# A change to a kernel

A Trainium2 kernel in Tile for eight cores. Each change is traced through the code before it is run; then its result is given, and at the end why.

## The inputs

From the reference program:

~~~python
kernel_name = 'mk_cond_seq_d2_seqx_r2_caf0f7'
~~~

The reference program's inputs, by name, type and shape, before any split over the cores:

~~~text
x: bfloat16 [16, 512, 512]
cond_2048: bfloat16 [16, 1024]
mask_BxS_ff1: bfloat16 [16, 512]
mask_BxSx1_fk1: bfloat16 [16, 512, 1]
L0_cond_norm_w: bfloat16 [512]
L0_cond_norm_b: bfloat16 [512]
L0_cond_q_w: bfloat16 [512, 512]
L0_cond_q_b: bfloat16 [512]
L0_cond_k_w: bfloat16 [512, 512]
L0_cond_k_b: bfloat16 [512]
L0_cond_v_w: bfloat16 [512, 512]
L0_cond_v_b: bfloat16 [512]
L0_cond_emb_w: bfloat16 [1024, 1024]
L0_cond_emb_b: bfloat16 [1024]
L0_cond_sb_norm_w: bfloat16 [512]
L0_cond_sb_norm_b: bfloat16 [512]
L0_cond_out_w: bfloat16 [512, 512]
L0_cond_out_b: bfloat16 [512]
L1_cond_ln_w: bfloat16 [512]
L1_cond_ln_b: bfloat16 [512]
L1_cond_Wq: bfloat16 [512, 512]
L1_cond_bq: bfloat16 [512]
L1_cond_Wk: bfloat16 [512, 512]
L1_cond_bk: bfloat16 [512]
L1_cond_Wv: bfloat16 [512, 512]
L1_cond_bv: bfloat16 [512]
L1_cond_W_emb: bfloat16 [1024, 1024]
L1_cond_b_emb: bfloat16 [1024]
L1_cond_ln2_w: bfloat16 [512]
L1_cond_ln2_b: bfloat16 [512]
L1_cond_W_out: bfloat16 [512, 512]
L1_cond_b_out: bfloat16 [512]
~~~

## The kernel

This version passes the check below.

~~~python
import numpy as np
import concourse.bass as bass
import concourse.tile as tile
from concourse import mybir
from concourse.libnrt import ArmIdentity, get_dma_mask_from_physical
F32 = mybir.dt.float32
BF = mybir.dt.bfloat16
ALU = mybir.AluOpType
ACTF = mybir.ActivationFunctionType
ENG = mybir.EngineType
AX = mybir.AxisListType
P = 128
T = 512
D = 512
NT = 4
KT = 4
H0, L0D = 16, 32
EPS = 1e-5
NB = 2
CORES = 8
def input_shard_spec():
    a = ("core_a", "core_b", "hbm")
    return {
        "x": (a, None, None),
        "cond_2048": (a, None),
        "mask_BxS_ff1": (a, None),
        "mask_BxSx1_fk1": (a, None, None),
    }
def _phys_of_rank(arm, rank):
    want = arm.logical - arm.logical % 8 + rank
    base = int(arm) - int(arm) % 8
    for k in range(base, base + 8):
        other = ArmIdentity(k, n=128)
        if other.logical == want:
            return other.pa
    raise AssertionError("rank not on this chip")
class Kern:
    def __init__(self, tc, ins, outs):
        self.tc, self.nc, self.ins, self.out = tc, tc.nc, ins, outs[0]
    def load(self):
        nc, ins = self.nc, self.ins
        c = self.const
        self.xs = [c.tile([P, NT, D], BF, name=f"x{b}") for b in range(NB)]
        src = [ins["x"][b].rearrange("(t p) d -> p t d", p=P) for b in range(NB)]
        self.W = {}
        for n in ("L0_cond_q_w", "L0_cond_k_w", "L0_cond_v_w", "L0_cond_out_w",
                  "L1_cond_Wq", "L1_cond_Wk", "L1_cond_Wv", "L1_cond_W_out"):
            self.W[n] = c.tile([P, KT, D], BF, name="w_" + n)
        for n in ("L0_cond_emb_w", "L1_cond_W_emb"):
            self.W[n] = c.tile([P, 8, 2 * D], BF, tag="emb", name="w_" + n)
        def ld(eng, n):
            eng.dma_start(out=self.W[n][:], in_=ins[n].rearrange("(k p) o -> p k o", p=P))
        self.rows = [c.tile([32, P], BF, name="rows0"), c.tile([P, P], BF, name="rows1")]
        self.col = {}
        self.nrows = [0, 0]
        def row(eng, i, key, ap, n):
            at = self.nrows[i]
            eng.dma_start(out=self.rows[i][at : at + n, :], in_=ap)
            self.col[key] = (i, at, n)
            self.nrows[i] += n
        def vec(n):
            return ins[n].rearrange("(k p) -> k p", p=P)
        for t in (0, 2):
            nc.sync.dma_start(out=self.xs[0][:, t : t + 2, :], in_=src[0][:, t : t + 2, :])
        for n in ("L0_cond_norm_w", "L0_cond_norm_b", "L0_cond_q_b", "L0_cond_k_b"):
            row(nc.scalar, 0, n, vec(n), 4)
        ld(nc.sync, "L0_cond_q_w")
        row(nc.gpsimd, 0, "mask0", ins["mask_BxS_ff1"].rearrange("b (t p) -> (b t) p", p=P), 8)
        ld(nc.sync, "L0_cond_k_w")
        ld(nc.sync, "L0_cond_v_w")
        self.brow = {}
        def br(eng, n):
            self.brow[n] = c.tile([P, D], BF, name="br_" + n)
            eng.dma_start(out=self.brow[n][:], in_=ins[n].rearrange("(o d) -> o d", o=1).broadcast_to([P, D]))
        br(nc.scalar, "L0_cond_v_b")
        nc.sync.dma_start(out=self.xs[1][:], in_=src[1])
        def rows_late():
            row(nc.sync, 1, "cond", ins["cond_2048"].rearrange("b (k p) -> (b k) p", p=P), 16)
            for n, k in (("L0_cond_sb_norm_w", 4), ("L0_cond_sb_norm_b", 4), ("L0_cond_emb_b", 8),
                         ("L1_cond_ln_w", 4), ("L1_cond_ln_b", 4), ("L1_cond_bq", 4),
                         ("L1_cond_ln2_w", 4), ("L1_cond_ln2_b", 4), ("L1_cond_b_emb", 8)):
                row(nc.sync, 1, n, vec(n), k)
            row(nc.sync, 1, "mask1", ins["mask_BxSx1_fk1"].rearrange("b (t p) o -> (b t) (p o)", p=P), 8)
        def weights_late():
            ld(nc.sync, "L0_cond_emb_w")
            br(nc.sync, "L0_cond_out_b")
            for n in ("L0_cond_out_w", "L1_cond_Wk", "L1_cond_Wv", "L1_cond_Wq"):
                ld(nc.sync, n)
            br(nc.sync, "L1_cond_bv")
            br(nc.sync, "L1_cond_b_out")
            ld(nc.sync, "L1_cond_W_out")
            ld(nc.sync, "L1_cond_W_emb")
        self.rows_late, self.weights_late = rows_late, weights_late
    def consts(self):
        nc, c = self.nc, self.const
        self.ident = c.tile([P, P], BF, name="ident")
        nc.gpsimd.memset(self.ident[:], 0.0)
        nc.gpsimd.affine_select(out=self.ident[:], in_=self.ident[:], compare_op=ALU.not_equal, fill=1.0,
                                base=0, pattern=[[-1, P]], channel_multiplier=1)
        self.ones = c.tile([1, P], BF, name="ones")
        nc.gpsimd.memset(self.ones[:], 1.0)
        self.mhalf = c.tile([P, 8], F32, name="mhalf")
        nc.gpsimd.memset(self.mhalf[:], -0.5)
        self.att_bd = []
        for i in range(NB):
            t = c.tile([P, 4, 130], BF, name=f"attbd{i}")
            nc.gpsimd.memset(t[:], 0.0)
            nc.gpsimd.memset(t[0:64, :, 128:129], 1.0)
            nc.gpsimd.memset(t[64:128, :, 129:130], 1.0)
            self.att_bd.append(t)
        self.cols = [c.tile([P, P], F32, name=f"cols{i}") for i in range(2)]
    def make_cols(self, i):
        nc, n = self.nc, self.nrows[i]
        pt = self.ps.tile([P, P], BF, tag="g", name=f"pt_rows{i}")
        nc.tensor.transpose(pt[:, :n], self.rows[i][:n, :], self.ident[:n, :n])
        nc.vector.tensor_copy(self.cols[i][:, :n], pt[:, :n])
    def C(self, key, i=None, n=1):
        w, at, cnt = self.col[key]
        if i is None:
            return self.cols[w][:, at : at + cnt]
        return self.cols[w][:, at + i : at + i + n]
    def mask_prep(self, m):
        nc, c = self.nc, self.const
        t = c.tile([P, 8], F32, name="t_" + m)
        nc.vector.tensor_scalar(t[:], self.C(m), -1.0, 1e6, ALU.add, ALU.mult)
        e, w = self.ew[m], self.mw[m]
        nc.scalar.activation(e[:], t[:], ACTF.Exp)
        nc.vector.tensor_tensor(w[:], e[:], self.C(m), ALU.mult)
    def cond_prep(self):
        nc, c = self.nc, self.const
        u = c.tile([P, 16], F32, name="u_c")
        nc.vector.tensor_scalar(u[:], self.C("cond"), 0.5, None, ALU.mult)
        th = c.tile([P, 16], F32, name="th_c")
        nc.scalar.activation(th[:], u[:], ACTF.Tanh)
        nc.vector.scalar_tensor_tensor(self.scT[:], th[:], 1.0, u[:], ALU.add, ALU.mult)
    LAT = 0.17
    INF = 1e9
    def op(self, eng, dur, ready, fn):
        at = ready + self.LAT
        if eng == "T":
            at = max(at, self.tpe)
            self.tpe = at + dur
        else:
            iv = self.busy[eng]
            for a, e in iv:
                if e <= at:
                    continue
                if a - at >= dur:
                    break
                at = max(at, e)
            iv.append((at, at + dur))
            iv.sort()
        self.ops.append((at, len(self.ops), fn))
        return at + dur
    def probe(self, eng, dur, ready):
        at = ready + self.LAT
        for a, e in self.busy[eng]:
            if e <= at:
                continue
            if a - at >= dur:
                break
            at = max(at, e)
        return at + dur
    def take(self, tag):
        pool = self.gslots() if tag == "g" else self.slots[tag]
        i = min(range(len(pool)), key=lambda k: pool[k])
        at = pool[i]
        assert at < self.INF, tag
        pool[i] = self.INF
        return pool, i, at
    def gslots(self):
        if self.att_left == 0 and min(self.slots["sc"]) < min(self.slots["g"]):
            return self.slots["sc"]
        return self.slots["g"]
    def gtile(self, sl, shape, dt, name):
        if sl[0] is self.slots["sc"]:
            return self.tile(self.pss, shape, dt, "sc", name)
        return self.tile(self.ps, shape, dt, "g", name)
    @staticmethod
    def free(slot, at):
        slot[0][slot[1]] = at
    def need(self, *tags):
        for tag in tags:
            while min(self.slots[tag]) >= self.INF:
                yield "t", tag
    def spawn(self, prio, gen):
        self.threads.append([prio, len(self.threads), gen, 0.0, "g", None])
    def advance(self):
        while self.threads:
            best = None
            for th in self.threads:
                prio, n, gen, ready, slot, key = th
                if key is not None and key[0] == "t":
                    ready = min(self.slots[key[1]])
                    if ready >= self.INF:
                        continue
                elif key is not None:
                    if key[1] not in self.done:
                        continue
                    ready = max(ready, self.done[key[1]])
                if slot == "sc":
                    ready = max(ready, sorted(self.slots["sc"])[1])
                elif slot == "g":
                    ready = max(ready, min(self.gslots()))
                k = (0, prio, n) if ready + self.LAT <= self.tpe + 0.02 else (1, ready, prio)
                if best is None or k < best[0]:
                    best = (k, th)
            th = best[1]
            try:
                r = next(th[2])
            except StopIteration:
                self.threads.remove(th)
                continue
            th[3], th[4], th[5] = 0.0, "-", None
            if isinstance(r, tuple) and r[0] in ("w", "t"):
                th[5] = r
            elif isinstance(r, tuple):
                th[3], th[4] = r
            else:
                th[3], th[4] = r, "g"
    def emit(self, lo, hi):
        for at, n, fn in sorted((o for o in self.ops if lo <= o[0] < hi), key=lambda o: o[:2]):
            fn()
    class Lazy:
        def __init__(self, make):
            self.make, self.t = make, None
        def __getitem__(self, k):
            if self.t is None:
                self.t = self.make()
            return self.t[k]
    def tile(self, pool, shape, dt, tag, name, **kw):
        return self.Lazy(lambda: pool.tile(shape, dt, tag=tag, name=name, **kw))
    def wtile(self, shape, dt, tag, name):
        return self.tile(self.work, shape, dt, tag, name, bufs=len(self.slots[tag]))
    def emb(self, L, ready):
        nc, c = self.nc, self.const
        wn, bn, gn, sn = (("L0_cond_emb_w", "L0_cond_emb_b", "L0_cond_sb_norm_w", "L0_cond_sb_norm_b"),
                          ("L1_cond_W_emb", "L1_cond_b_emb", "L1_cond_ln2_w", "L1_cond_ln2_b"))[L]
        yield ready
        sl = self.take("g")
        pe = self.gtile(sl, [P, 8, 2], F32, f"pe{L}")
        rhs = self.scT[:].rearrange("p (b k) -> p k b", b=2)
        def mm(j):
            for k in range(8):
                nc.tensor.matmul(pe[:, j, :], self.W[wn][:, k, j * P : (j + 1) * P], rhs[:, k, :],
                                 start=(k == 0), stop=(k == 7))
        r = max(ready, sl[2])
        for j in range(8):
            r = self.op("T", 0.22, r if j == 0 else 0, lambda j=j: mm(j))
            if j % 2 == 1:
                yield 0.0, "-"
        e = c.tile([P, 8, 2], F32, name=f"e{L}")
        half = c.tile([P, 4, 2], F32, name=f"half{L}")
        G = c.tile([P, 4, 2], F32, name=f"G{L}")
        S = c.tile([P, 4, 2], F32, name=f"S{L}")
        def col(key, n):
            return self.C(key).rearrange("p (j o) -> p j o", o=1).broadcast_to([P, n, 2])
        v = nc.vector
        r = self.op("D", 0.1, r, lambda: v.tensor_tensor(e[:], pe[:], col(bn, 8), ALU.add))
        self.free(sl, r)
        r = self.op("D", 0.08, r, lambda: v.tensor_scalar(half[:], e[:, 0:4, :], 1.0, 0.5, ALU.add, ALU.mult))
        self.op("D", 0.08, r, lambda: v.tensor_tensor(G[:], half[:], col(gn, 4), ALU.mult))
        r = self.op("D", 0.08, r, lambda: v.tensor_tensor(S[:], half[:], col(sn, 4), ALU.mult))
        r = self.op("D", 0.08, r, lambda: v.scalar_tensor_tensor(S[:], e[:, 4:8, :], 0.5, S[:], ALU.mult, ALU.add))
        self.GS[L] = (G, S)
        self.done["emb", L] = r
    def ln(self, src, ts, name, ready):
        nc = self.nc
        n = len(ts)
        yield from self.need("z")
        sl = self.take("z")
        mv = self.tile(self.small, [P, 2, 2], F32, "mv", f"mv_{name}")
        rs = self.tile(self.small, [P, 2], F32, "rs", f"rs_{name}")
        z = self.wtile([P, 2, D], BF, "z", f"z_{name}")
        r = 0
        for i, t in enumerate(ts):
            st = self.tile(self.small, [P, 6], F32, "st", f"st_{name}{t}")
            r1 = self.op("D", 0.6, ready[i], lambda st=st, t=t: nc.vector.bn_stats(st[:], src[:, t, :]))
            r1 = self.op("D", 0.08, r1, lambda st=st, i=i: nc.vector.bn_aggr(mv[:, i, :], st[:]))
            r = max(r, r1)
        def rstd():
            nc.gpsimd.tensor_scalar(rs[:, :n], mv[:, :n, 1], EPS, None, ALU.add)
            nc.gpsimd.tensor_tensor(rs[:, :n], rs[:, :n], self.mhalf[:, 0:n], ALU.pow)
        r = self.op("P", 1.0, r, rstd)
        rz = []
        for i, t in enumerate(ts):
            at = max(r, sl[2])
            e = "P" if self.probe("P", 1.54, at) < self.probe("D", 0.33, at) else "D"
            eng = nc.gpsimd if e == "P" else nc.vector
            rz.append(self.op(e, 1.54 if e == "P" else 0.33, at, lambda i=i, t=t, eng=eng: eng.tensor_scalar(
                z[:, i, :], src[:, t, :], mv[:, i, 0:1], rs[:, i : i + 1], ALU.subtract, ALU.mult)))
        self.rz = (z, sl, max(rz))
    def affine(self, eng, out, in_, w, b):
        nc = self.nc
        if eng == "A":
            nc.scalar.activation(out, in_, ACTF.Identity, scale=w, bias=b)
        else:
            nc.vector.tensor_scalar(out, in_, w, b, ALU.mult, ALU.add)
    def xpose(self, z, zs, n, name, r):
        nc = self.nc
        sl = self.take("g")
        pt = self.gtile(sl, [P, KT, n * P], BF, f"pt_{name}")
        def tr(k):
            for i in range(n):
                nc.tensor.transpose(pt[:, k, i * P : (i + 1) * P], z[:, i, k * P : (k + 1) * P], self.ident[:])
        r = max(r, sl[2])
        ends = []
        for k in range(KT):
            ends.append(self.op("T", 0.07 * n, r if k == 0 else 0, lambda k=k: tr(k)))
        self.free(zs, ends[-1])
        return pt, ends[-1], sl
    def to_xT(self, src, ts, wn, bn, xT, name, ready):
        yield from self.ln(src, ts, name, ready)
        rz = self.rz
        yield rz[2]
        self.to_xT2(rz, ts, wn, bn, xT, name)
    def to_xT2(self, rz, ts, wn, bn, xT, name):
        n, t0 = len(ts), ts[0] * P
        z, zs, r = rz
        pt, end, sl = self.xpose(z, zs, n, name, r)
        r = 0
        da, dd = 0.27 + 0.09 * n, 0.06 + 0.13 * n
        for k in range(KT):
            e = "A" if self.probe("A", da, end) < self.probe("D", dd, end) else "D"
            r = max(r, self.op(e, da if e == "A" else dd, end, lambda k=k, e=e: self.affine(
                e, xT[:, k, t0 : t0 + n * P], pt[:, k, :], self.C(wn, k), self.C(bn, k))))
        self.free(sl, r)
        self.rx = r
    def proj(self, lhs, rhs, n, name, ready, more=None):
        nc = self.nc
        sl = self.take("g")
        pt = self.gtile(sl, [P, 512], F32, name)
        def mm():
            for k in range(KT):
                nc.tensor.matmul(pt[:, :n], lhs(k), rhs(k), start=(k == 0), stop=(k == KT - 1 and more is None))
        idle = max(ready, sl[2]) - max(self.tpe, sl[2] + self.LAT) - 0.3
        if n == 512 and idle > 0.5:
            w = self.W["L0_cond_q_w"]
            def keep():
                for i in range(min(8, int(idle / 0.27))):
                    nc.tensor.matmul(pt[:, :n], self.ident[:], w[:, 0, :n], start=True, stop=True)
            self.op("T", idle, sl[2], keep)
        end = self.op("T", 0.05 + 0.9 * n / 512, max(ready, sl[2]), mm)
        if more is not None:
            end = self.op("T", 0.25, more[1], lambda: more[0](pt))
        return pt, end, sl
    def front0(self, b):
        nc = self.nc
        yield from self.need("xT")
        xs_, qs, ks, vs = (self.take(t) for t in ("xT", "QT", "KT", "V"))
        xT = self.wtile([P, KT, T], BF, "xT", f"xT0_{b}")
        QT = self.wtile([P, 4, T], BF, "QT", f"QT{b}")
        KTt = self.wtile([P, 4, T], BF, "KT", f"KT{b}")
        V = self.wtile([P, NT, H0, 33], BF, "V", f"V0_{b}")
        self.q0[b] = (QT, KTt, V, qs, ks, vs)
        rx = 0
        zs = []
        for ts in ([0, 1], [2, 3]):
            yield from self.ln(self.xs[b], ts, f"a{b}{ts[0]}", [2.5 + 0.4 * (t // 2) for t in ts] if b == 0 else [10.5, 10.5])
            zs.append(self.rz)
        if b == 0:
            self.op("D", 0.4, 5.5, self.prep0)
        for ts, rz in zip(([0, 1], [2, 3]), zs):
            yield rz[2]
            self.to_xT2(rz, ts, "L0_cond_norm_w", "L0_cond_norm_b", xT, f"a{b}{ts[0]}")
            rx = max(rx, self.rx)
        def ew(t):
            nc.gpsimd.tensor_copy(V[:, t, :, 32:33], self.ew["mask0"][:, b * 4 + t : b * 4 + t + 1].rearrange("p (a o) -> p a o", a=1).broadcast_to([P, H0, 1]))
        def qk(g):
            for i, (dst, wn, bn) in enumerate(((QT, "L0_cond_q_w", "L0_cond_q_b"), (KTt, "L0_cond_k_w", "L0_cond_k_b"))):
                yield max(rx, 7.8 + 1.7 * i)
                pq, end, sl = self.proj(lambda k, wn=wn: self.W[wn][:, k, g * P : (g + 1) * P], lambda k: xT[:, k, :], T, f"pq{b}{g}", max(rx, 7.8 + 1.7 * i))
                e = "A" if self.probe("A", 0.57, end) < self.probe("D", 0.66, end) else "D"
                def evac(e=e, dst=dst, pq=pq, bn=bn):
                    if e == "A":
                        nc.scalar.activation(dst[:, g, :], pq[:], ACTF.Identity, bias=self.C(bn, g))
                    else:
                        nc.vector.tensor_scalar(dst[:, g, :], pq[:], self.C(bn, g), None, ALU.add)
                r = self.op(e, 0.57 if e == "A" else 0.66, end, evac)
                self.free(sl, r)
                self.done["qk", b, g] = max(r, self.done.get(("q", b, g), 0))
                if i == 0:
                    self.done["q", b, g] = r
                    del self.done["qk", b, g]
        def v(t):
            yield from self.need("bm")
            s = self.mw["mask0"][:, b * 4 + t : b * 4 + t + 1]
            bs = self.take("bm")
            bm = self.wtile([P, D], BF, "bm", f"bm0_{b}{t}")
            rb = self.op("P", 0.14, 7.5, lambda: ew(t))
            rb = self.op("P", 1.54, max(bs[2], 9.7), lambda: nc.gpsimd.tensor_scalar(bm[:], self.brow["L0_cond_v_b"][:], s, None, ALU.mult))
            rw = max(rx, 11.2)
            yield rw
            pv, end, sl = self.proj(lambda k: xT[:, k, t * P : (t + 1) * P], lambda k: self.W["L0_cond_v_w"][:, k, :], T, f"pv{b}{t}", rw)
            r = self.op("D", 0.66, max(end, rb), lambda: nc.vector.scalar_tensor_tensor(
                V[:, t, :, 0:32], pv[:].rearrange("p (h l) -> p h l", h=H0), s,
                bm[:].rearrange("p (h l) -> p h l", h=H0), ALU.mult, ALU.add))
            self.free(sl, r)
            self.free(bs, r)
            self.done["v", b, t] = r
            self.rv = end
        yield from qk(0)
        for t in range(NT):
            yield from v(t)
            if t == 1:
                yield from qk(1)
        for g in range(2, 4):
            yield from qk(g)
        self.free(xs_, self.tpe)
    def att0(self, b):
        nc = self.nc
        yield "w", ("qk", b, 0)
        QT, KTt, V, qs, ks, vs = self.q0[b]
        yield from self.need("y")
        ysl = self.take("y")
        y = self.wtile([P, NT, D], BF, "y", f"y0_{b}")
        self.y0[b] = (y, ysl)
        pend = []
        def av(half, g, prs, r):
            sl = self.take("g")
            py = self.gtile(sl, [P, 2, 4, 33], F32, f"py{b}{g}{half}")
            def mm():
                for j in range(2):
                    for rr in range(4):
                        for mt in range(NT):
                            nc.tensor.matmul(py[:, j, rr, :], prs[mt // 2][0][:, rr, mt % 2, j * P : (j + 1) * P], V[:, mt, 4 * g + rr, :],
                                             start=(mt == 0), stop=(mt == NT - 1))
            end = self.op("T", 0.9, max(r, sl[2]), mm)
            for pr, ps in prs:
                self.free(ps, end)
            rd = self.rcp[b][:, (half * 4 + g) * 8 : (half * 4 + g) * 8 + 8].rearrange("p (j r o) -> p j r o", j=2, o=1)
            e = self.op("D", 0.12, end, lambda: nc.vector.reciprocal(rd, py[:, :, :, 32:33]))
            e = self.op("D", 0.34, e, lambda: nc.vector.tensor_tensor(
                y[:, half * 2 : half * 2 + 2, g * P : (g + 1) * P].rearrange("p j (r l) -> p j r l", r=4),
                py[:, :, :, 0:32], rd.broadcast_to([P, 2, 4, 32]), ALU.mult))
            self.free(sl, e)
            if g == 3:
                self.done["y0", b, half] = e
            return end
        for half in range(2):
            q0 = half * 256
            for g in range(4):
                if half == 0:
                    yield "w", ("qk", b, g)
                rq = self.done["qk", b, g]
                prs, r = [], 0
                for mp in range(2):
                    yield from self.need("pr")
                    yield max(rq, min(self.slots["pr"])), "sc"
                    yield from self.need("pr")
                    psl = self.take("pr")
                    pr = self.tile(self.pp, [P, 4, 2, 256], BF, "probs", f"probs{b}{g}{half}{mp}")
                    prs.append((pr, psl))
                    s0, s1 = self.take("sc"), self.take("sc")
                    sc = [self.tile(self.pss, [P, 2, 2, 256], F32, "sc", f"sc{b}{g}{half}{mp}{i}") for i in range(2)]
                    def mm(mp=mp, sc=sc, g=g, q0=q0):
                        for j in range(2):
                            mt = 2 * mp + j
                            for rr in range(4):
                                rows = slice(32 * rr, 32 * rr + 32)
                                nc.tensor.matmul(sc[rr // 2][:, rr % 2, j, :], KTt[rows, g, mt * P : (mt + 1) * P], QT[rows, g, q0 : q0 + 256], start=True, stop=True)
                    end = self.op("T", 0.65, max(rq, s0[2], s1[2]), mm)
                    for i, sl in enumerate((s0, s1)):
                        r = self.op("A", 0.905, max(end, psl[2]), lambda i=i, pr=pr, sc=sc: nc.scalar.activation(
                            pr[:, 2 * i : 2 * i + 2, :, :], sc[i][:], ACTF.Exp))
                        self.free(sl, r)
                    if mp == 0 and pend:
                        if half == 0 and g == 1:
                            yield "w", ("v", b, 3)
                        p = pend.pop()
                        ra = max(p[3], self.done["v", b, 3])
                        yield ra
                        av(p[0], p[1], p[2], ra)
                pend.append((half, g, prs, r))
        p = pend.pop()
        yield p[3]
        end = av(*p)
        for sl in (qs, ks, vs):
            self.free(sl, end)
        self.att_left -= 1
    def post(self, L, b, y, ry, xb, dst, ts, name):
        nc = self.nc
        wn = ("L0_cond_out_w", "L1_cond_W_out")[L]
        n = len(ts)
        yield from self.ln(y, ts, f"p{name}", ry)
        z, zs, r = self.rz
        yield "w", ("emb", L)
        r = max(r, self.done["emb", L])
        G, S = self.GS[L]
        yield from self.need("hT", "th")
        yield r
        yield from self.need("hT", "th")
        hs, ths = self.take("hT"), self.take("th")
        pt, end, sl = self.xpose(z, zs, n, f"p{name}", r)
        hT = self.wtile([P, KT, 2 * P], BF, "hT", f"hT{name}")
        th = self.wtile([P, KT, 2 * P], BF, "th", f"th{name}")
        w = n * P
        rr = []
        for k in range(KT):
            da, dd = 0.27 + 0.09 * n, 0.06 + 0.13 * n
            e = "A" if self.probe("A", 2 * da, end) < self.probe("D", dd, end) else "D"
            rd = self.op(e, da if e == "A" else dd, max(end, hs[2]), lambda k=k, e=e: self.affine(
                e, hT[:, k, :w], pt[:, k, :], G[:, k, b : b + 1], S[:, k, b : b + 1]))
            ra = self.op("A", 0.27 + 0.09 * n, max(end, ths[2]), lambda k=k: nc.scalar.activation(
                th[:, k, :w], pt[:, k, :], ACTF.Tanh, scale=G[:, k, b : b + 1], bias=S[:, k, b : b + 1]))
            rr.append(max(ra, rd))
        self.free(sl, max(rr))
        r = 0
        for kk in (0, 2):
            r = max(r, self.op("D", 0.06 + 0.27 * n, max(rr[kk : kk + 2]), lambda kk=kk: nc.vector.scalar_tensor_tensor(
                th[:, kk : kk + 2, :w], th[:, kk : kk + 2, :w], 1.0, hT[:, kk : kk + 2, :w], ALU.add, ALU.mult)))
        self.free(hs, r)
        for i, t in enumerate(ts):
            yield r
            at = max(r, self.tpe) + 1.2
            byact = self.probe("A", 0.49, at + 0.25) < self.probe("D", 0.62, at)
            xr = self.xready[L, b]
            po, end, sl = self.proj(lambda k, i=i: th[:, k, i * P : (i + 1) * P], lambda k: self.W[wn][:, k, :], 512, f"po{name}{t}", r,
                                    (lambda po, t=t: nc.tensor.matmul(po[:], self.ident[:], xb[:, t, :], start=False, stop=True), xr) if byact else None)
            if byact:
                e = self.op("A", 0.49, end, lambda po=po, t=t: nc.scalar.copy(dst[:, t, :], po[:]))
            else:
                e = self.op("D", 0.62, max(end, xr), lambda po=po, t=t: nc.vector.tensor_tensor(dst[:, t, :], po[:], xb[:, t, :], ALU.add))
            self.free(sl, e)
            self.done["x", L, b, t] = e
        self.free(ths, end)
    def addbias(self, src, bn, ts, dst, r):
        e = r
        for t in ts:
            e = self.op("P", 1.11, r, lambda t=t: self.nc.gpsimd.tensor_tensor(dst[:, t, :], src[:, t, :], self.brow[bn][:], ALU.add))
        return e
    def mid(self, b, ts):
        nc = self.nc
        half = ts[-1] // 2
        yield "w", ("y0", b, half)
        if b not in self.x1:
            self.x1[b] = self.wtile([P, NT, D], BF, "x1", f"x1_{b}")
        x1 = self.x1[b]
        r = self.done["y0", b, half]
        self.xready[0, b] = max(self.xready.get((0, b), 0), self.addbias(self.xs[b], "L0_cond_out_b", ts, self.xs[b], 26.0))
        y, ysl = self.y0[b]
        yield from self.post(0, b, y, [r] * len(ts), self.xs[b], x1, ts, f"0{b}{ts[0]}")
        if ts[-1] == 3:
            self.free(ysl, self.tpe)
        if b not in self.st:
            yield from self.need("xT", "KT", "QT", "V")
            st = self.st[b] = {}
            for k, tag, shape in (("xT", "xT", [P, KT, T]), ("EK", "KT", [P, NT, D]), ("EQ", "QT", [P, 4, T]), ("V", "V", [P, NT, 4, 129])):
                st[k] = self.wtile(shape, BF, tag, f"{k}1_{b}")
                st["s", k] = self.take(tag)
        st = self.st[b]
        rs = max(st["s", k][2] for k in ("xT", "EK", "EQ", "V"))
        xT, EK, V, EQ = st["xT"], st["EK"], st["V"], st["EQ"]
        rx1 = [max(self.done["x", 0, b, t], rs) for t in ts]
        yield from self.to_xT(x1, ts, "L1_cond_ln_w", "L1_cond_ln_b", xT, f"l1{b}{ts[0]}", rx1)
        rx = self.rx
        self.xready[1, b] = max(self.xready.get((1, b), 0), self.addbias(x1, "L1_cond_b_out", ts, x1, rx))
        n, t0 = len(ts) * P, ts[0] * P
        for t in ts:
            s = self.mw["mask1"][:, b * 4 + t : b * 4 + t + 1]
            yield rx
            pk, end, sl = self.proj(lambda k, t=t: xT[:, k, t * P : (t + 1) * P], lambda k: self.W["L1_cond_Wk"][:, k, :], 512, f"pk1{b}{t}", rx)
            e1 = self.op("A", 0.48, end, lambda pk=pk, t=t: nc.scalar.activation(EK[:, t, :], pk[:], ACTF.Exp))
            self.free(sl, e1)
            yield rx
            self.op("P", 0.14, max(rs, rx - 3.0), lambda t=t: nc.gpsimd.tensor_copy(
                V[:, t, :, 128:129], self.ew["mask1"][:, b * 4 + t : b * 4 + t + 1].rearrange("p (a o) -> p a o", a=1).broadcast_to([P, 4, 1])))
            pv, end, sl = self.proj(lambda k, t=t: xT[:, k, t * P : (t + 1) * P], lambda k: self.W["L1_cond_Wv"][:, k, :], 512, f"pv1{b}{t}", rx,
                                    (lambda pv: nc.tensor.matmul(pv[:], self.ones[0:1, :], self.brow["L1_cond_bv"][0:1, :], start=False, stop=True), 0))
            byact = self.probe("A", 0.52, end) < self.probe("D", 0.66, end)
            def evac(pv=pv, t=t, s=s, byact=byact):
                src = pv[:].rearrange("p (h l) -> p h l", h=4)
                if byact:
                    nc.scalar.activation(V[:, t, :, 0:128], src, ACTF.Copy, scale=s)
                else:
                    nc.vector.tensor_scalar(V[:, t, :, 0:128], src, s, None, ALU.mult)
            e2 = self.op("A" if byact else "D", 0.52 if byact else 0.66, end, evac)
            self.free(sl, e2)
            self.done["kv1", b, t] = max(e1, e2)
        rf = 0
        for g in range(4):
            yield rx
            pq, end, sl = self.proj(lambda k, g=g: self.W["L1_cond_Wq"][:, k, g * P : (g + 1) * P], lambda k: xT[:, k, t0 : t0 + n], n, f"pq1{b}{g}", rx)
            e = self.op("A", 0.27 + 0.09 * len(ts), end, lambda pq=pq, g=g: nc.scalar.activation(
                EQ[:, g, t0 : t0 + n], pq[:, :n], ACTF.Exp, bias=self.C("L1_cond_bq", g)))
            self.free(sl, e)
            rf = max(rf, e)
        st["left"] = st.get("left", NT) - len(ts)
        if st["left"] == 0:
            self.free(st["s", "xT"], end)
        for t in ts:
            self.done["f1", b, t] = rf
    def l1(self, b):
        nc = self.nc
        for t in range(NT):
            yield "w", ("kv1", b, t)
        yield from self.need("y")
        ysl = self.take("y")
        y = self.wtile([P, NT, D], BF, "y", f"y1_{b}")
        self.y1[b] = (y, ysl)
        st, bd = self.st[b], self.att_bd[b]
        r0 = max(self.done["kv1", b, t] for t in range(NT))
        e = 0
        for q2 in range(2):
            yield r0
            sl = self.take("g")
            pa = self.gtile(sl, [P, 2, 129], F32, f"pa{b}{q2}")
            def mm(pa=pa, q2=q2):
                for j in range(2):
                    q = q2 * 2 + j
                    for t in range(NT):
                        nc.tensor.matmul(pa[:, j, :], st["EK"][:, t, q * P : (q + 1) * P], st["V"][:, t, q, :], start=(t == 0), stop=(t == NT - 1))
            end = self.op("T", 0.55, max(r0, sl[2]), mm)
            rk = self.rcp[b][:, 64 + 2 * q2 : 66 + 2 * q2].rearrange("p (j o) -> p j o", o=1)
            r1 = self.op("D", 0.1, end, lambda rk=rk, pa=pa: nc.vector.reciprocal(rk, pa[:, :, 128:129]))
            def bdw(hh, rk=rk, pa=pa, q2=q2):
                s = slice(64 * hh, 64 * hh + 64)
                nc.vector.tensor_tensor(bd[s, q2 * 2 : q2 * 2 + 2, 64 * hh : 64 * hh + 64], pa[s, :, 64 * hh : 64 * hh + 64],
                                        rk[s, :, :].broadcast_to([64, 2, 64]), ALU.mult)
            r2 = self.op("D", 0.21, r1, lambda f=bdw: f(0))
            r2 = max(r2, self.op("D", 0.21, r1, lambda f=bdw: f(1)))
            self.free(sl, r2)
            e = max(e, r2)
        for k in ("EK", "V"):
            self.free(st["s", k], end)
        self.done["bd", b] = e
    def last(self, b, ts):
        nc = self.nc
        for t in ts:
            yield "w", ("f1", b, t)
        yield "w", ("bd", b)
        st, bd, (y, ysl) = self.st[b], self.att_bd[b], self.y1[b]
        r0 = max(self.done["bd", b], max(self.done["f1", b, t] for t in ts))
        ry = []
        for t in ts:
            r = 0
            for q2 in range(2):
                yield r0
                sl = self.take("g")
                py = self.gtile(sl, [P, 2, 130], F32, f"py1{b}{t}{q2}")
                def mm(py=py, t=t, q2=q2):
                    for j in range(2):
                        q = q2 * 2 + j
                        nc.tensor.matmul(py[:, j, :], st["EQ"][:, q, t * P : (t + 1) * P], bd[:, q, :], start=True, stop=True)
                end = self.op("T", 0.15, max(r0, sl[2]), mm)
                at = 68 + 8 * t + 4 * q2
                rq = self.rcp[b][:, at : at + 4].rearrange("p (q h o) -> p q h o", q=2, o=1)
                e = self.op("D", 0.1, end, lambda py=py, rq=rq: nc.vector.reciprocal(rq, py[:, :, 128:130].rearrange("p q (h o) -> p q h o", o=1)))
                e = self.op("D", 0.34, e, lambda py=py, rq=rq, t=t, q2=q2: nc.vector.tensor_tensor(
                    y[:, t, q2 * 256 : q2 * 256 + 256].rearrange("p (q h l) -> p q h l", q=2, h=2),
                    py[:, :, 0:128].rearrange("p q (h l) -> p q h l", h=2), rq.broadcast_to([P, 2, 2, 64]), ALU.mult))
                self.free(sl, e)
                r = max(r, e)
            ry.append(r)
        st["left2"] = st.get("left2", NT) - len(ts)
        if st["left2"] == 0:
            self.free(st["s", "EQ"], end)
        x1 = self.x1[b]
        yield from self.post(1, b, y, ry, x1, x1, ts, f"1{b}{ts[0]}")
        st["left3"] = st.get("left3", NT) - len(ts)
        if st["left3"] == 0:
            self.free(ysl, self.tpe)
    def send(self, cc, si, b, ts):
        tc, nc = self.tc, self.nc
        res, recv = self.res[b], self.recv[si]
        t0, n = ts[0], len(ts)
        sem = cc.sems[si]
        ov = self.out.rearrange("(r b) t d -> b r t d", b=NB)
        for arm in tc.SwitchCoreId([ENG.Pool, ENG.SP], n=128):
            rank = arm.logical % 8
            dst = _phys_of_rank(arm, 0)
            if rank == 0:
                inc = 0
                for r in range(1, 8):
                    src = _phys_of_rank(arm, r)
                    inc += bin(get_dma_mask_from_physical(src.phys, dst.phys)).count("1")
                if not self.waited:
                    cc.wait_entry_barrier(synchronizes=[recv[:]])
                cc.wait_inc(sem, inc, acquire=[recv[:]])
                rows = slice(t0 * P, (t0 + n) * P)
                nc.sync.dma_start(out=ov[b, 0, rows, :].rearrange("(t p) d -> p t d", p=P), in_=res[:, t0 : t0 + n, :])
                nc.sync.dma_start(out=ov[b, 1:8, rows, :], in_=recv[:])
            else:
                cc.remote_dma(recv[rank - 1].rearrange("(t p) d -> p t d", p=P), res[:, t0 : t0 + n, :], remote_sem=sem, pid=dst.pnc,
                              routing_id=dst.rid, dma_engine_mask=get_dma_mask_from_physical(arm.pa.phys, dst.phys))
        self.waited = True
    def run(self):
        tc, nc = self.tc, self.nc
        with tc.tile_pool(name="const", bufs=1) as self.const, \
             tc.tile_pool(name="work", bufs=2) as self.work, \
             tc.tile_pool(name="pp", bufs=5) as self.pp, \
             tc.tile_pool(name="small", bufs=8) as self.small, \
             tc.tile_pool(name="dram", bufs=1, space=bass.MemoryType.DRAM) as dram, \
             tc.tile_pool(name="pss", bufs=3, space=bass.MemoryType.PSUM) as self.pss, \
             tc.tile_pool(name="ps", bufs=2, space=bass.MemoryType.PSUM) as self.ps:
            self.x1, self.st, self.y0, self.y1, self.q0, self.xready = {}, {}, {}, {}, {}, {}
            self.GS = {}
            self.ew, self.mw = ({m: self.const.tile([P, 8], F32, name=f"{k}_{m}") for m in ("mask0", "mask1")} for k in ("ew", "mw"))
            self.busy = {e: [] for e in "DAP"}
            self.ops = []
            self.slots = {k: [0.0] * n for k, n in dict(g=2, sc=3, pr=5, z=4, hT=3, th=4, y=3, xT=3, QT=3, KT=3, V=3, bm=4, x1=2).items()}
            self.done, self.threads, self.tpe, self.att_left = {}, [], 0.0, NB
            self.tiles = [[[0, 1], [2, 3]], [[0, 1], [2, 3]]]
            sets = [(0, [0, 1]), (0, [2, 3]), (1, [0]), (1, [1]), (1, [2]), (1, [3])]
            self.recv = [dram.tile([7, len(ts) * P, D], BF, name=f"recv{i}") for i, (b, ts) in enumerate(sets)]
            self.rcp = [self.const.tile([P, 100], F32, name=f"rcp{b}") for b in range(NB)]
            self.waited = False
            with tc.collective(replica_groups=[list(range(8))], shared_outs=[r[:] for r in self.recv], sems=len(sets)) as cc:
                self.load()
                self.consts()
                self.rows_late()
                self.weights_late()
                def prep0():
                    self.make_cols(0)
                    self.mask_prep("mask0")
                self.prep0 = prep0
                pw = self.ps.tile([P, 512], F32, tag="g", name="pwarm")
                for i in range(26):
                    nc.tensor.matmul(pw[:, 0:128], self.ident[:], self.ident[:], start=True, stop=True)
                def setup():
                    yield 20.0, "-"
                    def prep():
                        self.make_cols(1)
                        self.mask_prep("mask1")
                        self.cond_prep()
                    self.scT = self.const.tile([P, 16], BF, name="scT")
                    r = self.op("T", 0.1, 20.0, prep)
                    yield from self.emb(0, 27.0)
                    yield from self.emb(1, self.tpe + 16.0)
                self.spawn(2, self.front0(0))
                self.spawn(0, self.att0(0))
                self.spawn(3, self.front0(1))
                self.spawn(1, self.att0(1))
                self.spawn(4, setup())
                for b in range(NB):
                    for ts in self.tiles[b]:
                        self.spawn(5 + b, self.mid(b, ts))
                    self.spawn(5 + b, self.l1(b))
                    for ts in self.tiles[b] if b == 0 else [[t] for t in range(NT)]:
                        self.spawn(5 + b + 0.1 * ts[0], self.last(b, ts))
                self.advance()
                self.res = self.x1
                for i, (b, ts) in enumerate(sets):
                    self.op("P", 0.4, max(self.done["x", 1, b, t] for t in ts), lambda i=i, b=b, ts=ts: self.send(cc, i, b, ts))
                with tc.manual_schedule(engines={ENG.PE, ENG.DVE, ENG.Activation, ENG.Pool}):
                    self.emit(0, 1e9)
                if PRINT:
                    import collections
                    for e in "DAP":
                        print(e, round(sum(b - a for a, b in self.busy[e]), 1))
                    print("model end", max(o[0] for o in self.ops), {k: round(v, 1) for k, v in self.done.items() if k[0] in ("x", "y0", "qk", "bd", "emb")})
PRINT = True
def kernel(tc, ins, outs):
    Kern(tc, ins, outs).run()
~~~

## The check

Each version is built for the chip and then run in the instruction-level simulator with its race detector on. The run must end, and the outputs must be finite and agree with the reference within bounds. A version can fail by a data race, a semaphore race, a deadlock, NaN or inf, wrong values, a read of memory that it has not written, or a refusal by the build. The simulator fills memory that was never written with NaN and refuses most reads of bytes that still belong to an earlier tile. Tile gives a tile its slot at its first write; tiles of one tag take their slots in the order in which the code first writes them, while other ready work may be reordered; a deadlock over slots is found when the kernel is built. The race detector takes semaphore waits and drains, with what follows from them, as order. Queue order serves between TensorE's matmuls and transposes, except in the row-tile case below; on another engine it does not order a compute instruction's write after an earlier compute instruction's read, whatever the distance. It also counts as data races, when nothing orders them, two engines on one PSUM bank and 32-partition quadrant, reads included; two matmuls from different row tiles of one tiling mode into one bank and quadrant; and two Pool instructions in which different Q7 cores both read or both write the same 16 partitions, the cores being counted from each operand's start partition. A wait on an engine's compute instruction covers its earlier compute instructions. Most reads of SBUF or PSUM bytes last written under another tensor's name are refused, padding included.

## Change 1, to the kernel above

~~~diff
--- before.py
+++ after.py
@@ -340,9 +340,9 @@
                 for i in range(min(8, int(idle / 0.27))):
                     nc.tensor.matmul(pt[:, :n], self.ident[:], w[:, 0, :n], start=True, stop=True)
             self.op("T", idle, sl[2], keep)
-        end = self.op("T", 0.05 + 0.9 * n / 512, max(ready, sl[2]), mm)
+        end = self.op("T", 0.06 + 1.03 * n / 512, max(ready, sl[2]), mm)
         if more is not None:
-            end = self.op("T", 0.25, more[1], lambda: more[0](pt))
+            end = self.op("T", 0.27, more[1], lambda: more[0](pt))
         return pt, end, sl
     def front0(self, b):
         nc = self.nc
@@ -512,7 +512,7 @@
         self.free(hs, r)
         for i, t in enumerate(ts):
             yield r
-            at = max(r, self.tpe) + 1.2
+            at = max(r, self.tpe) + 1.3
             byact = self.probe("A", 0.49, at + 0.25) < self.probe("D", 0.62, at)
             xr = self.xready[L, b]
             po, end, sl = self.proj(lambda k, i=i: th[:, k, i * P : (i + 1) * P], lambda k: self.W[wn][:, k, :], 512, f"po{name}{t}", r,
~~~

### Trace

1. Hunk 1, `proj`: the main matmul's modelled duration goes from `0.05 + 0.9 * n / 512` to `0.06 + 1.03 * n / 512`, and the `more` matmul's from 0.25 to 0.27. Hunk 2, `post`: `at` uses 1.3 in place of 1.2, which feeds only `byact`. No shape, index, tile, bank or semaphore is named. What can move includes the emission order, the engine picks and the slot times.

2. Sizes: n = 512 goes from 0.95 to 1.09, n = 256 from 0.50 to 0.575. No tile is added, so space stays as it was.

3. Can a consumer now be emitted before its producer? `op` starts at `ready + self.LAT` or later and returns `at + dur`; `emit` sorts by `at`. An op given its producer's end therefore sorts after it under any positive duration. The evacuations take `end`, the bias matmul takes `more[1]` and cannot start before `tpe`, and the residual matmul takes `xr`.

4. Some ready times are constants. `prep0` sits on D from 5.5, `ew` on Pool from 7.5, the first four `bm` tiles from 9.7: those precede or ignore the PE times. `addbias` on `xs[b]` uses 26.0 and overwrites what `ln(self.xs[b])` reads. For b = 1 those reads are placed from 10.5 when `front0(1)` first runs, with four z slots for two `front0` threads. They do not depend on projection length by any visible amount, so the overwrite stays behind them.

5. Slots: is a tile's first write emitted before an old holder's last reader? `max(ready, sl[2])` in `proj`, `xpose` and `av`, `max(end, hs[2])` for hT and `max(end, psl[2])` for probs hold the first write to the freed time. The last reader starts before that time, so live tiles never exceed the counts. For n = 512, `keep` writes the same `pt` at `sl[2] + LAT` or later, and the real group opens with `start=(k == 0)`.

6. Can `assert at < self.INF` fire? `proj` callers free their g slot before the next yield; only `emb` holds `pe` over yields, one at a time since the two `emb` calls are sequential. The second g slot remains. Probs: one thread holds at most 3 before `av` frees 2; with 5 slots, the other waits in `need("pr")`, and the holder waits only for `("v", b, 3)`, which needs no probs.

7. `if b not in self.st:` is followed by a yielding `need`. Could both `mid` threads of one b pass it? For b = 0, `front0` uses two of three KT, QT and V slots, leaving one. For b = 1, a block needs `att0(0)` unfinished when `y0` of b = 1 is done; `att0(0)` has priority 0 over 1 and starts earlier, so 0.14 per projection does not reverse this.

8. One unmodelled allocation is `pt_rows1` in `make_cols(1)`, tag g, run as a T op of 0.1 from 20.0. With two g tiles live there, its transpose would wait for an evacuation emitted later, behind `prep`'s own DVE copy: a cycle. How many are live? The projection just ended holds one, its evacuation starting at least 0.17 later. A second needs the earlier tile's evacuation delayed past a whole projection, now 1.09. DVE evacuations cost 0.66 and `av`'s pair 0.46, below the PE time per projection, and score matmuls use `sc`. Longer projections widen that margin, though the exact state near 20 is not computed by hand.

9. Correction to step 8's scope: `prep0` also allocates `pt_rows0` without a slot, on D.

10. Changed engine picks: `byact` selects `nc.scalar.copy` plus the identity matmul, or the DVE add. Both yield `po + xb`, both write `dst`, and both read PSUM from engines allowed to. The `more is None` stop flag follows the same choice.

11. Sends: each is placed after the `done["x", 1, b, t]` of its tiles, on Pool. `self.waited` is set at emission, so whichever send is emitted first carries the entry barrier on rank 0, and each set has its own `cc.sems[si]`. A permuted order is the same on every core.

12. Weighing: the values are untouched and order follows modelled dependences. The riskiest access is `pt_rows1`'s unmodelled g slot, where a reshuffle could deadlock; `self.free(sl, r)` after short evacuations keeps a slot open in all likelihood. Forecast: the version passes.

Verdict before the run: it passes the check (chance of passing: 84 in 100).

### Result

The version deadlocked.

~~~text
concourse.bass_interp.DeadlockException: Deadlock detected!
Tile w_L1_cond_W_emb_140 (needed by I-198, InstDMACopy from kernel.py::52) is waiting for a slot of tag 'emb' of pool 'const' (bufs=1); all of that tag's slots are held by w_L0_cond_emb_w_139.
Tile pt_rows1_602 (needed by I-603, InstMatmult from kernel.py::115) is waiting for a slot of tag 'g' of pool 'ps' (bufs=2); all of that tag's slots are held by pt_a10_577, pt_a12_589.
If the tiles on a line above must be live at the same time, raise bufs= for their tag or give some of them another tag.
Core 0, ins I-604, InstTensorCopy from kernel.py::116 deadlocked waiting for instruction I-603, InstMatmult from kernel.py::115 to complete in instruction I-604
Core 0, ins I-606, InstTensorScalarPtr from kernel.py::125 deadlocked waiting for instruction I-604, InstTensorCopy from kernel.py::116 to complete in instruction I-606
Core 0, ins I-607, InstActivation from kernel.py::127 deadlocked waiting for instruction I-606, InstTensorScalarPtr from kernel.py::125 to complete in instruction I-607
Core 0, ins I-608, InstTensorTensor from kernel.py::128 deadlocked waiting for instruction I-604, InstTensorCopy from kernel.py::116 to complete in instruction I-608
Core 0, ins I-608, InstTensorTensor from kernel.py::128 deadlocked waiting for instruction I-607, InstActivation from kernel.py::127 to complete in instruction I-608
Core 0, ins I-608, InstTensorTensor from kernel.py::128 deadlocked waiting for instruction I-606, InstTensorScalarPtr from kernel.py::125 to start in instruction I-608
Core 0, ins I-610, InstTensorScalarPtr from kernel.py::132 deadlocked waiting for instruction I-604, InstTensorCopy from kernel.py::116 to complete in instruction I-610
Core 0, ins I-610, InstTensorScalarPtr from kernel.py::132 deadlocked waiting for instruction I-608, InstTensorTensor from kernel.py::128 to start in instruction I-610
[cut]
~~~

## Trying a fix

Step 8 names this cycle: pt_rows1_602 (I-603) waits for tag g, held by pt_a10_577 and pt_a12_589, while copy I-604 waits for I-603, ahead of the evacuations on DVE. The message is cut. Both make_cols calls need modelled slots, since step 9's pt_rows0 shares the omission.

~~~diff
--- before.py
+++ after.py
@@ -360,5 +360,7 @@
             zs.append(self.rz)
         if b == 0:
-            self.op("D", 0.4, 5.5, self.prep0)
+            sl = self.take("g")
+            r = self.op("D", 0.4, max(5.5, sl[2]), self.prep0)
+            self.free(sl, r)
         for ts, rz in zip(([0, 1], [2, 3]), zs):
             yield rz[2]
@@ -719,5 +721,5 @@
                     nc.tensor.matmul(pw[:, 0:128], self.ident[:], self.ident[:], start=True, stop=True)
                 def setup():
-                    yield 20.0, "-"
+                    yield 20.0
                     def prep():
                         self.make_cols(1)
@@ -725,5 +727,7 @@
                         self.cond_prep()
                     self.scT = self.const.tile([P, 16], BF, name="scT")
-                    r = self.op("T", 0.1, 20.0, prep)
+                    sl = self.take("g")
+                    r = self.op("T", 0.1, max(20.0, sl[2]), prep)
+                    self.free(sl, r + 0.3)
                     yield from self.emb(0, 27.0)
                     yield from self.emb(1, self.tpe + 16.0)
~~~

Each rows tile now starts after its slot's former evacuations are emitted, and its own copy is emitted before the next holder. prep0 finds both slots free, so its order should stay. prep may move later, but emb follows it in the same thread, and post waits for emb. The remaining risk is a reshuffle that exposes another unmodelled order, such as the st allocation in mid; the same durations otherwise stay in force. Chance of passing: 84 in 100.

The patched version passed the check.

The run confirms that the deadlock is gone; the patched version was not run on a chip. The patch cures the fault for the check and keeps all of change 1. It gives up `setup`'s start without a free "g" slot. No run tested the `prep0` hunk alone. "ahead of the evacuations on DVE" guesses at left-out lines: an evacuation may also sit on Activation, behind `prep`'s `Exp` or `Tanh`.

## Why change 1 failed

Under `manual_schedule` the order on PE, DVE, Activation and Pool is the one in which `emit` calls the ops. A tile's first write must therefore sort after the evacuations that free its slot if work that waits for that write is called ahead of them on their engine, and only `take` and `free` give the model that order. `setup` queued `prep` from 20.0 with neither. Before change 1 only the modelled times protected `prep`; the longer projection times moved the modelled PE clock around it.

On a chip. The build stops while the instructions are being ordered, so no program exists and nothing reaches a chip.

The trace in hindsight. Step 8 found the tile, the tag and the cycle, then closed it wrongly. It counted holders only as `proj` and `av` tiles and claimed "Longer projections widen that margin". `xpose` also takes "g": two `to_xT2` calls of `front0(1)` can hold both slots, each until four evacuations end. The step admitted that the state near 20 was "not computed by hand", yet the verdict rested on it. The code showed an op at a floor of 20.0 with no `take`, and a change that moves the PE work around it.

Step 9 noted the same omission for `pt_rows0`; the patched version reserves a slot there, though no message blames that tile. Step 5's count of live tiles held only for tiles that go through `take`. Step 6 is about the assert in `take` and says nothing of a tile that never calls `take`. Step 12's claim that short evacuations keep "a slot open in all likelihood" repeats the error of step 8, and its forecast was false. Step 2's 1.09 is right for n = 512.

To carry over. When a change alters durations in a hand-modelled schedule, list every pool tile allocated without a modelled slot and count all holders of its tag, transposes included, at its emission time. A margin that rests on modelled times alone stays open.
